# A change to a kernel

A Trainium2 kernel in Tile for eight cores. Each change is traced through the code before it is run; then its result is given, and at the end why.

## The inputs

From the reference program:

~~~python
kernel_name = 'mk_adj_preln_d1_adj_r2_899ddf'
_drawn_inputs = setup_float32
def setup_float32(seed: int=0):
    np.random.seed(seed)
    _w = jnp.asarray
    def _rec_inputs():
        import jax
        import jax.numpy as jnp
        _gk = jax.random.key(0)
        x = 7.22e-05 + 1 * jax.random.normal(jax.random.fold_in(_gk, 1), (4096, 512), jnp.float32)
        _a = jax.random.bernoulli(jax.random.fold_in(_gk, 2), 0.000976562, (4096, 4096))
        _af = _a.astype(jnp.float32)
        adj = _af
        return (x, adj)
    x, adj = _rec_inputs()
    def _L0_gnn_setup():
        import jax, jax.numpy as jnp
        import numpy as np
        N = 4096
        D = 512
        key = jax.random.key(0)
        ks = jax.random.split(key, 13)
        w_scale = 1.0 / np.sqrt(D)
        inp = {'query': jax.random.normal(ks[0], (N, D), dtype=jnp.float32), 'key': jax.random.normal(ks[1], (N, D), dtype=jnp.float32), 'value': jax.random.normal(ks[2], (N, D), dtype=jnp.float32), 'adj_matrix': jax.random.randint(ks[3], (N, N), 0, 2).astype(jnp.float32), 'Wq': jax.random.normal(ks[4], (D, D), dtype=jnp.float32) * w_scale, 'bq': jax.random.normal(ks[5], (D,), dtype=jnp.float32) * 0.01, 'Wk': jax.random.normal(ks[6], (D, D), dtype=jnp.float32) * w_scale, 'bk': jax.random.normal(ks[7], (D,), dtype=jnp.float32) * 0.01, 'Wv': jax.random.normal(ks[8], (D, D), dtype=jnp.float32) * w_scale, 'bv': jax.random.normal(ks[9], (D,), dtype=jnp.float32) * 0.01, 'Wm': jax.random.normal(ks[10], (D, D), dtype=jnp.float32) * w_scale, 'bm': jax.random.normal(ks[11], (D,), dtype=jnp.float32) * 0.01}
        return inp
    _L0_gnn_all = _L0_gnn_setup()
    _L0_gnn_in = {k: v for k, v in _L0_gnn_all.items() if k in ('key', 'value', 'Wq', 'bq', 'Wk', 'bk', 'Wv', 'bv', 'Wm', 'bm')}
    del _L0_gnn_all
    return {'x': x, 'adj': adj, 'L0_gnn_key': _L0_gnn_in['key'], 'L0_gnn_value': _L0_gnn_in['value'], 'L0_gnn_Wq': _L0_gnn_in['Wq'], 'L0_gnn_bq': _L0_gnn_in['bq'], 'L0_gnn_Wk': _L0_gnn_in['Wk'], 'L0_gnn_bk': _L0_gnn_in['bk'], 'L0_gnn_Wv': _L0_gnn_in['Wv'], 'L0_gnn_bv': _L0_gnn_in['bv'], 'L0_gnn_Wm': _L0_gnn_in['Wm'], 'L0_gnn_bm': _L0_gnn_in['bm']}
def setup_float32(seed=0):
    import zlib
    import numpy as np
    out = dict(_drawn_inputs(seed))
    spreads = {}
    factors = {'L0_gnn_bq': 45.838, 'L0_gnn_bk': 64.0, 'L0_gnn_bv': 6.794, 'L0_gnn_bm': 6.348}
    for name, (base, spread) in spreads.items():
        noise = np.random.default_rng([zlib.crc32(name.encode()), seed]).standard_normal(out[name].shape)
        drawn = base * np.exp(spread * noise) if base else spread * noise
        out[name] = jnp.asarray(drawn.astype(out[name].dtype))
    for name, factor in factors.items():
        out[name] = (out[name] * factor).astype(out[name].dtype)
    return out
def setup_inputs():
    return {k: jnp.asarray(v).astype(jnp.bfloat16) for k, v in setup_float32(0).items()}
~~~

## The kernel

This version passes the check below.

~~~python
import contextlib
import ml_dtypes
import numpy as np
import concourse.bass as bass
from concourse import mybir
CORES = ("core_a", "core_b", "hbm")
def input_shard_spec():
    return {
        "x": (CORES, None),
        "adj": (CORES, None),
        "L0_gnn_Wv": (None, ("core_a", "core_b")),
        "L0_gnn_Wm": ("hbm", None),
    }
def kernel(tc, ins, outs):
    nc = tc.nc
    bf = mybir.dt.bfloat16
    f32 = mybir.dt.float32
    ALU = mybir.AluOpType
    ACT = mybir.ActivationFunctionType
    ENG = mybir.EngineType
    P = 128
    N, D = 4096, 512
    NB = 4
    DC = D // P
    W = 1024
    NJ = N // W
    MC = N // P
    H = 256
    DOWN, UP = 1e-9, 1e9
    QS = DOWN / 64.0
    TINY = 1e-5 * DOWN
    u16 = mybir.dt.uint16
    out = outs[0]
    x, adj = ins["x"], ins["adj"]
    key, value = ins["L0_gnn_key"], ins["L0_gnn_value"]
    Wq, bq = ins["L0_gnn_Wq"], ins["L0_gnn_bq"]
    Wk, bk = ins["L0_gnn_Wk"], ins["L0_gnn_bk"]
    Wv, bv = ins["L0_gnn_Wv"], ins["L0_gnn_bv"]
    Wm, bm = ins["L0_gnn_Wm"], ins["L0_gnn_bm"]
    eye = nc.inline_tensor(np.eye(P, dtype=ml_dtypes.bfloat16), name="eye")
    ALL = {ENG.PE, ENG.SP, ENG.Pool, ENG.DVE, ENG.Activation}
    with contextlib.ExitStack() as st:
        const = st.enter_context(tc.sbuf_pool(name="const", bufs=1))
        work = st.enter_context(tc.sbuf_pool(name="work", bufs=2))
        zpool = st.enter_context(tc.sbuf_pool(name="zpool", bufs=3))
        ps_s = st.enter_context(tc.psum_pool(name="ps_s", bufs=1))
        ps_u = st.enter_context(tc.psum_pool(name="ps_u", bufs=2))
        ps_m = st.enter_context(tc.psum_pool(name="ps_m", bufs=2))
        st.enter_context(tc.manual_schedule(engines=ALL))
        def ctile(shape, dt, name, tag=None):
            return const.tile(shape, dt, name=name, tag=tag or name)
        turn = [0]
        def two_banks(shape):
            turn[0] ^= 1
            return ps_s.tile(shape, f32, name=f"ps{turn[0]}")
        x_sb = ctile([P, NB, D], bf, "x_sb")
        xr = x[:, :].rearrange("(b p) d -> p b d", p=P)
        Wq_sb = ctile([P, DC, D], bf, "Wq_sb")
        Wk_sb = ctile([P, DC, D], bf, "Wk_sb")
        Wqr = Wq[:, :].rearrange("(c p) d -> p c d", p=P)
        Wkr = Wk[:, :].rearrange("(c p) d -> p c d", p=P)
        nc.sync.dma_start(out=Wq_sb[:, 0:2, :], in_=Wqr[:, 0:2, :])
        nc.scalar.dma_start(out=Wk_sb[:, 0:2, :], in_=Wkr[:, 0:2, :])
        nc.sync.dma_start(out=x_sb[:, 0:2, :], in_=xr[:, 0:2, :])
        for c in (2, 3):
            nc.scalar.dma_start(out=Wk_sb[:, c, :], in_=Wkr[:, c, :])
            nc.sync.dma_start(out=Wq_sb[:, c, :], in_=Wqr[:, c, :])
        ident = ctile([P, P], bf, "ident")
        nc.gpsimd.dma_start(out=ident[:], in_=eye[:, :])
        bcol = [ctile([P, DC], bf, f"bcol{i}") for i in range(3)]
        bm_bc = ctile([P, D], bf, "bm_bc")
        def load_bias(i, t):
            with nc.allow_non_contiguous_dma(reason="bias columns"):
                nc.gpsimd.dma_start(out=bcol[i][:], in_=t[:].rearrange("(c p) -> p c", p=P))
        load_bias(0, bq)
        load_bias(1, bk)
        keyT = [ctile([P, DC, W], bf, f"keyT{j}") for j in range(NJ)]
        adj_sb = [ctile([P, N], bf, f"adj{b}") for b in range(NB)]
        def load_key(i):
            nc.sync.dma_start_transpose(out=keyT[i // 2][:, :, (i % 2) * 512:(i % 2 + 1) * 512],
                                        in_=key[i * 512:(i + 1) * 512, :])
        def load_adj(b, j):
            js = slice(j * W, (j + 1) * W)
            nc.sync.dma_start(out=adj_sb[b][:, js], in_=adj[b * P:(b + 1) * P, js])
        nc.sync.dma_start(out=x_sb[:, 2:4, :], in_=xr[:, 2:4, :])
        for j in range(NJ):
            load_key(2 * j)
            if j:
                load_adj(0, j)
            load_key(2 * j + 1)
            if not j:
                load_adj(0, j)
            load_adj(1, j)
            if j == 1:
                load_adj(2, 0)
        val = [ctile([P, 8, D], bf, f"val{j}") for j in range(4)]
        WmT = ctile([P, DC, H], bf, "WmT")
        Wv_sb = ctile([P, DC, P], bf, "Wv_sb")
        def load_val(j, eng=nc.sync):
            eng.dma_start(out=val[j][:], in_=value[j * W:(j + 1) * W, :].rearrange("(c p) d -> p c d", p=P))
        nc.sync.dma_start_transpose(out=WmT[:], in_=Wm[:, :])
        nc.sync.dma_start(out=Wv_sb[:], in_=Wv[:, :].rearrange("(c p) d -> p c d", p=P))
        nc.sync.dma_start(out=adj_sb[2][:, W:], in_=adj[2 * P:3 * P, W:])
        load_val(0)
        warm = ctile([P, 512], bf, "warm")
        nc.vector.memset(warm[:], 0.0)
        eps = ctile([P, 1], f32, "eps")
        nc.vector.memset(eps[:], 1e-5)
        for i in range(9):
            pw = ps_u.tile([P, 512], f32, name="pu")
            nc.tensor.matmul(pw[:], warm[:, 0:P], warm[:], start=True, stop=True)
        stats = ctile([P, NB, 6], f32, "stats")
        mv = ctile([P, NB, 2], f32, "mv")
        rstd = ctile([P, NB], f32, "rstd")
        nmr = ctile([P, NB], f32, "nmr")
        hT = ctile([P, DC, D], bf, "hT")
        def norm_stats(h2):
            bs = slice(2 * h2, 2 * h2 + 2)
            for b in (2 * h2, 2 * h2 + 1):
                nc.vector.bn_stats(out=stats[:, b, :], in_=x_sb[:, b, :])
            for b in (2 * h2, 2 * h2 + 1):
                nc.vector.bn_aggr(out=mv[:, b, :], in_=stats[:, b, :])
            nc.scalar.activation(rstd[:, bs], mv[:, bs, 1], ACT.Sqrt, bias=eps[:])
        def norm_apply(h2):
            bs = slice(2 * h2, 2 * h2 + 2)
            nc.vector.reciprocal(rstd[:, bs], rstd[:, bs])
            nc.vector.scalar_tensor_tensor(out=nmr[:, bs], in0=mv[:, bs, 0], scalar=-1.0, in1=rstd[:, bs],
                                           op0=ALU.mult, op1=ALU.mult)
            hs = []
            for b in (2 * h2, 2 * h2 + 1):
                h = work.tile([P, D], bf, name="h")
                nc.scalar.activation(h[:], x_sb[:, b, :], ACT.Relu, bias=nmr[:, b:b + 1], scale=rstd[:, b:b + 1])
                hs.append(h)
            return hs
        def flip(b, h, copy):
            pt = ps_m.tile([P, D], bf, name="pt")
            for c in range(DC):
                nc.tensor.transpose(pt[:, c * P:(c + 1) * P], h[:, c * P:(c + 1) * P], ident[:])
            copy(hT[:, :, b * P:(b + 1) * P], pt[:].rearrange("p (c n) -> p c n", c=DC))
        norm_stats(0)
        h01 = norm_apply(0)
        A = ctile([P, DC, D], bf, "A", "A")
        pa = [two_banks([P, 2, D]) for _ in range(2)]
        def a_part(c, d):
            nc.tensor.matmul(pa[d // 2][:, d % 2, :], Wq_sb[:, c, d * P:(d + 1) * P], Wk_sb[:, c, :],
                             start=c == 0, stop=c == DC - 1)
        for c in (0, 1):
            for d in range(DC):
                a_part(c, d)
        bq_bc = ctile([P, DC, P], bf, "bq_bc")
        nc.vector.tensor_copy(bq_bc[:], bcol[0][:, :].unsqueeze(2).to_broadcast([P, DC, P]))
        for d in range(DC):
            a_part(2, d)
        for d in range(DC):
            a_part(3, d)
            if d % 2 == 1:
                nc.vector.tensor_copy(A[:, d - 1, :], pa[d // 2][:, 0, :])
                nc.scalar.copy(A[:, d, :], pa[d // 2][:, 1, :])
        flip(0, h01[0], nc.vector.tensor_copy)
        flip(1, h01[1], nc.scalar.copy)
        pc = ps_m.tile([P, 12], f32, name="pt")
        for d in range(DC):
            for c in range(DC):
                nc.tensor.matmul(pc[:, d:d + 1], Wk_sb[:, c, d * P:(d + 1) * P], bcol[0][:, c:c + 1], start=c == 0, stop=c == DC - 1)
        for d in range(DC):
            for c in range(DC):
                nc.tensor.matmul(pc[:, 4 + d:5 + d], Wq_sb[:, c, d * P:(d + 1) * P], bcol[1][:, c:c + 1], start=c == 0, stop=c == DC - 1)
        for c in range(DC):
            nc.tensor.matmul(pc[:, 8:9], bq_bc[:, c, :], bcol[1][:, c:c + 1], start=c == 0, stop=c == DC - 1)
        bqk = ctile([P, 9], f32, "bqk")
        nc.vector.tensor_scalar(bqk[:], pc[:, 0:9], QS, None, op0=ALU.mult)
        wcol = ctile([P, DC], bf, "wcol")
        nc.vector.tensor_copy(wcol[:], pc[:, 4:8])
        qkT = ctile([P, DC, D], bf, "qkT")
        cst = ctile([P, NB], f32, "cst")
        def query(h2, dve):
            ns = slice(h2 * 2 * P, (h2 + 1) * 2 * P)
            pb = ps_m.tile([P, 2], f32, name="pt")
            for b in (0, 1):
                for c in range(DC):
                    nc.tensor.matmul(pb[:, b:b + 1], hT[:, c, ns.start + b * P:ns.start + (b + 1) * P], wcol[:, c:c + 1],
                                     start=c == 0, stop=c == DC - 1)
            nc.scalar.activation(cst[:, 2 * h2:2 * h2 + 2], pb[:], ACT.Identity, bias=bqk[:, 8:9], scale=QS)
            pq = [(ps_m if d % 2 else ps_u).tile([P, 2 * P], f32, name="pt" if d % 2 else "pu") for d in range(DC)]
            for d in range(DC):
                for c in range(DC):
                    nc.tensor.matmul(pq[d][:], A[:, c, d * P:(d + 1) * P], hT[:, c, ns], start=c == 0, stop=c == DC - 1)
                if dve and d % 2 == 0:
                    nc.vector.tensor_scalar(qkT[:, d, ns], pq[d][:], QS, bqk[:, d:d + 1], op0=ALU.mult, op1=ALU.add)
                else:
                    nc.scalar.activation(qkT[:, d, ns], pq[d][:], ACT.Identity, bias=bqk[:, d:d + 1], scale=QS)
        zb = [None] * NB
        mx = ctile([P, NB, NJ], f32, "mx")
        nm = ctile([P, NB], bf, "nm")
        sm = ctile([P, NB, NJ], f32, "sm")
        rinv = ctile([P, NB], f32, "rinv")
        def scores(b, j, how=None, between=None):
            if j == 0:
                zb[b] = zpool.tile([P, N], bf, name="zb") if b < 3 else ctile([P, N], bf, "z3", "keyT0")
            ps = two_banks([P, W])
            for half in range(2):
                hs = slice(half * 512, (half + 1) * 512)
                for c in range(DC):
                    nc.tensor.matmul(ps[:, hs], qkT[:, c, b * P:(b + 1) * P], keyT[j][:, c, hs],
                                     start=c == 0, stop=c == DC - 1)
            if between:
                between()
            js = slice(j * W, (j + 1) * W)
            s = work.tile([P, W], bf, name="s", bufs=5)
            if how == "dve":
                nc.vector.scalar_tensor_tensor(out=s[:], in0=ps[:], scalar=cst[:, b:b + 1], in1=adj_sb[b][:, js],
                                               op0=ALU.add, op1=ALU.mult)
            else:
                nc.scalar.activation(s[:], ps[:], ACT.Identity, bias=cst[:, b:b + 1])
                eng = nc.gpsimd if how == "pool" else nc.vector
                eng.tensor_tensor(out=s[:], in0=s[:], in1=adj_sb[b][:, js], op=ALU.mult)
            pending.append((b, j, s))
            advance()
        pending = []
        halves = []
        def advance(lag=1):
            new = None
            if len(pending) > lag:
                b, j, t = pending.pop(0)
                m = work.tile([P, W], bf, name="m", bufs=3)
                nc.vector.tensor_scalar(m[:].bitcast(u16), t[:].bitcast(u16), 0x7FFF, None, op0=ALU.bitwise_and)
                new = (b, j, t, m)
            if halves:
                masked()
            if new:
                nc.vector.tensor_scalar(new[3][:], new[3][:], TINY, None, op0=ALU.is_lt)
                halves.append(new)
        def masked():
            b, j, t, m = halves.pop(0)
            js = slice(j * W, (j + 1) * W)
            nc.vector.tensor_tensor_reduce(out=zb[b][:, js], in0=t[:], in1=m[:], scale=UP,
                                           scalar=-3e38 if j == 0 else mx[:, b, j - 1:j],
                                           op0=ALU.subtract, op1=ALU.max, accum_out=mx[:, b, j:j + 1])
            if j == NJ - 1:
                nc.vector.tensor_scalar(nm[:, b:b + 1], mx[:, b, NJ - 1:NJ], -1.0, None, op0=ALU.mult)
        probs_T = [ctile([P, MC, P], bf, f"PT{i}") for i in range(NB)]
        def expo(b, j):
            js = slice(j * W, (j + 1) * W)
            nc.scalar.activation(zb[b][:, js], zb[b][:, js], ACT.Exp, bias=nm[:, b:b + 1], accum_out=sm[:, b, j:j + 1])
            nc.sync.dma_start_transpose(out=probs_T[b][:, j * 8:(j + 1) * 8, :], in_=zb[b][:, js])
        def norm_sum(b):
            nc.vector.reduce_sum(rinv[:, b:b + 1], sm[:, b, :], axis=mybir.AxisListType.X)
            nc.vector.reciprocal(rinv[:, b:b + 1], rinv[:, b:b + 1])
        norm_stats(1)
        query(0, True)
        h23 = norm_apply(1)
        scores(0, 0)
        def flips():
            flip(2, h23[0], nc.scalar.copy)
            flip(3, h23[1], nc.scalar.copy)
        scores(1, 0, "pool", flips)
        load_bias(2, bv)
        nc.gpsimd.dma_start(out=bm_bc[:], in_=bm[:].partition_broadcast(P))
        scores(0, 1)
        query(1, False)
        scores(1, 1, "pool")
        scores(2, 0, "pool")
        scores(0, 2)
        spare = ctile([P, 1], f32, "spare")
        nc.scalar.activation(spare[:], eps[:], ACT.Exp)
        scores(1, 2, "pool")
        scores(0, 3)
        advance(0)
        scores(1, 3)
        advance(0)
        advance(0)
        share = ctile([P, H + 2], bf, "share")
        shares = ctile([P, 8, H + 2], bf, "shares", "adj0")
        pb = ps_m.tile([P, H], f32, name="pt")
        for c in range(DC):
            nc.tensor.matmul(pb[:], Wv_sb[:, c, :], WmT[:, c, :], start=c == 0, stop=c == DC - 1)
        nc.scalar.copy(share[:, 0:H], pb[:])
        pb = ps_m.tile([P, 2], f32, name="pt")
        for k in range(2):
            for c in range(DC):
                nc.tensor.matmul(pb[:, k:k + 1], WmT[:, c, k * P:(k + 1) * P], bcol[2][:, c:c + 1], start=c == 0, stop=c == DC - 1)
        nc.scalar.copy(share[:, H:], pb[:])
        with tc.collective(replica_groups=[list(range(8))], shared_outs=[shares[:]], sems=1) as cc:
            inc = cc.remote_dma_broadcast_einops(shares[:], share[:], remote_sem=cc.sems[0], repeat="R p f -> S p R f")
            cc.wait_inc(cc.sems[0], inc, acquire=[shares[:]])
        nc.gpsimd.dma_start(out=adj_sb[3][:], in_=adj[3 * P:4 * P, :])
        scores(2, 1, "pool")
        expo(0, 0)
        expo(0, 1)
        scores(2, 2, "dve")
        expo(0, 2)
        scores(2, 3, "pool")
        expo(0, 3)
        load_val(1)
        load_val(2)
        load_val(3)
        expo(1, 0)
        scores(3, 0, "pool")
        expo(1, 1)
        scores(3, 1, "dve")
        expo(1, 2)
        scores(3, 2, "pool")
        expo(1, 3)
        scores(3, 3, "dve")
        expo(2, 0)
        advance(0)
        advance(0)
        expo(2, 1)
        expo(2, 2)
        expo(2, 3)
        for j in range(NJ):
            expo(3, j)
        every = [ctile([P, 8, D], bf, f"every{b}", f"adj{b + 1}") for b in range(3)]
        last = ctile([P, 8, D], bf, "last", "keyT1")
        outr = out[:, :].rearrange("(r b p) f -> b p r f", r=8, p=P)
        outl = out[:, :].rearrange("(r b p) f -> b p r f", r=8, p=64)
        def attend_first(b):
            uT = work.tile([P, DC, P], bf, name="uT128")
            pu = [ps_u.tile([P, P], f32, name="pu") for _ in range(2)] + [ps_m.tile([P, P], f32, name="pt") for _ in range(2)]
            for m in range(MC):
                for i in range(DC):
                    nc.tensor.matmul(pu[i][:], val[m // 8][:, m % 8, i * P:(i + 1) * P], probs_T[b][:, m, :],
                                     start=m == 0, stop=m == MC - 1)
            for i in range(DC):
                nc.vector.tensor_copy(uT[:, i, :], pu[i][:])
            return uT
        def attend(b, n0, n, engines, after=()):
            uT = work.tile([P, DC, n], bf, name=f"uT{n}")
            for i in range(DC):
                pu = ps_u.tile([P, n], f32, name="pu")
                for m in range(MC):
                    nc.tensor.matmul(pu[:], val[m // 8][:, m % 8, i * P:(i + 1) * P], probs_T[b][:, m, n0:n0 + n],
                                     start=m == 0, stop=m == MC - 1)
                if engines[i] == "v":
                    nc.vector.tensor_copy(uT[:, i, :], pu[:])
                else:
                    nc.scalar.copy(uT[:, i, :], pu[:])
                if i < len(after) and after[i]:
                    after[i]()
            return uT
        def rows(b, p0, n, uT, n0):
            po = ps_m.tile([P, 2, H], f32, name="pt")[p0:p0 + n]
            for c in range(DC):
                nc.tensor.matmul(po, uT[:, c, n0:n0 + n], shares[:, 2 * c:2 * c + 2, 0:H], start=c == 0, stop=c == DC - 1)
            mine = work.tile([P, D], bf, name="mine")[p0:p0 + n]
            nc.vector.scalar_tensor_tensor(out=mine, in0=po.rearrange("p a f -> p (a f)"), scalar=rinv[p0:p0 + n, b:b + 1],
                                           in1=xb[p0:p0 + n, b, :], op0=ALU.mult, op1=ALU.add)
            return mine
        xb = ctile([P, NB, D], bf, "xb", "A")
        brow = ctile([P, D], f32, "brow", "Wq_sb")
        col_bc = ctile([P, 2, 2, P], bf, "col_bc", "bq_bc")
        nc.gpsimd.tensor_copy(col_bc[:], shares[:, 0:2, H:].unsqueeze(3).to_broadcast([P, 2, 2, P]))
        uT0 = attend_first(0)
        pb = ps_m.tile([P, D], f32, name="pt")
        for k in range(4):
            nc.tensor.matmul(pb[:, k * P:(k + 1) * P], col_bc[:, k // 2, k % 2, :], ident[:], start=True, stop=True)
        nc.vector.tensor_tensor(out=brow[:], in0=pb[:], in1=bm_bc[:], op=ALU.add)
        for b in range(NB):
            nc.gpsimd.tensor_tensor(out=xb[:, b, :], in0=x_sb[:, b, :], in1=brow[:], op=ALU.add)
        for b in range(NB):
            norm_sum(b)
        m0 = []
        uT1 = attend(1, 0, P, "ssss", (lambda: m0.append(rows(0, 0, P, uT0, 0)),))
        m0 = m0[0]
        with tc.collective(replica_groups=[list(range(8))], shared_outs=[e[:] for e in every + [last]], sems=5) as cc:
            def send(k, dst, mine):
                inc = cc.remote_dma_broadcast_einops(dst, mine, remote_sem=cc.sems[k], repeat="R p f -> S p R f")
                cc.wait_inc(cc.sems[k], inc, acquire=[dst])
            def out_block(b, m):
                send(b, every[b][:], m)
                nc.sync.dma_start(out=outr[b], in_=every[b][:])
            def out_rows(b, uT):
                out_block(b, rows(b, 0, P, uT, 0))
            def out_half(i, uT):
                m = rows(3, i * 64, 64, uT, 0)
                send(3 + i, last[i * 64:i * 64 + 64], m)
                nc.sync.dma_start(out=outl[6 + i], in_=last[i * 64:i * 64 + 64])
            out_block(0, m0)
            out_rows(1, uT1)
            uT2 = attend(2, 0, P, "ssss")
            uT3 = attend(3, 0, 64, "ssss", (lambda: out_rows(2, uT2),))
            uT4 = attend(3, 64, 64, "ssss", (lambda: out_half(0, uT3),))
            out_half(1, uT4)
~~~

## The check

Each version is built for the chip and then run in the instruction-level simulator with its race detector on. The run must end, and the outputs must be finite and agree with the reference within bounds. A version can fail by a data race, a semaphore race, a deadlock, NaN or inf, wrong values, a read of memory that it has not written, or a refusal by the build. The simulator fills memory that was never written with NaN and refuses most reads of bytes that still belong to an earlier tile. Tile gives a tile its slot at its first write; tiles of one tag take their slots in the order in which the code first writes them, while other ready work may be reordered; a deadlock over slots is found when the kernel is built. The race detector takes semaphore waits and drains, with what follows from them, as order. Queue order serves between TensorE's matmuls and transposes, except in the row-tile case below; on another engine it does not order a compute instruction's write after an earlier compute instruction's read, whatever the distance. It also counts as data races, when nothing orders them, two engines on one PSUM bank and 32-partition quadrant, reads included; two matmuls from different row tiles of one tiling mode into one bank and quadrant; and two Pool instructions in which different Q7 cores both read or both write the same 16 partitions, the cores being counted from each operand's start partition. A wait on an engine's compute instruction covers its earlier compute instructions. Most reads of SBUF or PSUM bytes last written under another tensor's name are refused, padding included.

## Change 1, to the kernel above

~~~diff
--- before.py
+++ after.py
@@ -8,6 +8,7 @@
     return {
         "x": (CORES, None),
         "adj": (CORES, None),
+        "L0_gnn_Wk": (None, CORES),
         "L0_gnn_Wv": (None, ("core_a", "core_b")),
         "L0_gnn_Wm": ("hbm", None),
     }
@@ -26,6 +27,8 @@
     NJ = N // W
     MC = N // P
     H = 256
+    E = D // 8
+    GROUPS = [list(range(8))]
     DOWN, UP = 1e-9, 1e9
     QS = DOWN / 64.0
     TINY = 1e-5 * DOWN
@@ -56,136 +59,149 @@
         x_sb = ctile([P, NB, D], bf, "x_sb")
         xr = x[:, :].rearrange("(b p) d -> p b d", p=P)
         Wq_sb = ctile([P, DC, D], bf, "Wq_sb")
-        Wk_sb = ctile([P, DC, D], bf, "Wk_sb")
+        Wk_sb = ctile([P, DC, E], bf, "Wk_sb")
         Wqr = Wq[:, :].rearrange("(c p) d -> p c d", p=P)
-        Wkr = Wk[:, :].rearrange("(c p) d -> p c d", p=P)
-        nc.sync.dma_start(out=Wq_sb[:, 0:2, :], in_=Wqr[:, 0:2, :])
-        nc.scalar.dma_start(out=Wk_sb[:, 0:2, :], in_=Wkr[:, 0:2, :])
-        nc.sync.dma_start(out=x_sb[:, 0:2, :], in_=xr[:, 0:2, :])
-        for c in (2, 3):
-            nc.scalar.dma_start(out=Wk_sb[:, c, :], in_=Wkr[:, c, :])
-            nc.sync.dma_start(out=Wq_sb[:, c, :], in_=Wqr[:, c, :])
-        ident = ctile([P, P], bf, "ident")
-        nc.gpsimd.dma_start(out=ident[:], in_=eye[:, :])
         bcol = [ctile([P, DC], bf, f"bcol{i}") for i in range(3)]
         bm_bc = ctile([P, D], bf, "bm_bc")
-        def load_bias(i, t):
+        ident = ctile([P, P], bf, "ident")
+        partA = ctile([P, DC + 1, E], bf, "partA")
+        A = ctile([P, DC + 1, 8, E], bf, "A")
+        warm = ctile([P, 512], bf, "warm")
+        eps = ctile([P, 1], f32, "eps")
+        def load_bias(i, t, eng=nc.gpsimd):
             with nc.allow_non_contiguous_dma(reason="bias columns"):
-                nc.gpsimd.dma_start(out=bcol[i][:], in_=t[:].rearrange("(c p) -> p c", p=P))
-        load_bias(0, bq)
-        load_bias(1, bk)
+                eng.dma_start(out=bcol[i][:], in_=t[:].rearrange("(c p) -> p c", p=P))
+        nc.sync.dma_start(out=x_sb[:, 0, :], in_=xr[:, 0, :])
+        nc.scalar.dma_start(out=Wk_sb[:], in_=Wk[:, :].rearrange("(c p) d -> p c d", p=P))
+        nc.sync.dma_start(out=Wq_sb[:, 0:2, :], in_=Wqr[:, 0:2, :])
+        load_bias(0, bq, nc.scalar)
+        nc.sync.dma_start(out=Wq_sb[:, 2:4, :], in_=Wqr[:, 2:4, :])
+        nc.sync.dma_start(out=x_sb[:, 1, :], in_=xr[:, 1, :])
+        nc.sync.dma_start(out=x_sb[:, 2:4, :], in_=xr[:, 2:4, :])
         keyT = [ctile([P, DC, W], bf, f"keyT{j}") for j in range(NJ)]
         adj_sb = [ctile([P, N], bf, f"adj{b}") for b in range(NB)]
         def load_key(i):
             nc.sync.dma_start_transpose(out=keyT[i // 2][:, :, (i % 2) * 512:(i % 2 + 1) * 512],
                                         in_=key[i * 512:(i + 1) * 512, :])
-        def load_adj(b, j):
+        def load_adj(b, j, eng=nc.sync):
             js = slice(j * W, (j + 1) * W)
-            nc.sync.dma_start(out=adj_sb[b][:, js], in_=adj[b * P:(b + 1) * P, js])
-        nc.sync.dma_start(out=x_sb[:, 2:4, :], in_=xr[:, 2:4, :])
+            eng.dma_start(out=adj_sb[b][:, js], in_=adj[b * P:(b + 1) * P, js])
+        val = [ctile([P, 8, D], bf, f"val{j}") for j in range(4)]
+        WmT = ctile([P, DC, H], bf, "WmT")
+        Wv_sb = ctile([P, DC, P], bf, "Wv_sb")
+        def load_val(j, eng=nc.sync):
+            eng.dma_start(out=val[j][:], in_=value[j * W:(j + 1) * W, :].rearrange("(c p) d -> p c d", p=P))
+        nc.vector.memset(warm[:], 0.0)
+        nc.vector.memset(eps[:], 1e-5)
+        nc.vector.memset(partA[:, DC, :], 0.0)
+        def heat(n):
+            for i in range(n):
+                pw = ps_u.tile([P, 512], f32, name="pu")
+                nc.tensor.matmul(pw[:], warm[:, 0:P], warm[:], start=True, stop=True)
+        stats = ctile([P, NB, 6], f32, "stats")
+        mv = ctile([P, NB, 2], f32, "mv")
+        rstd = ctile([P, NB], f32, "rstd")
+        nmr = ctile([P, NB], f32, "nmr")
+        hT = ctile([P, DC, D], bf, "hT")
+        def norm(bs):
+            n = slice(bs[0], bs[-1] + 1)
+            for b in bs:
+                nc.vector.bn_stats(out=stats[:, b, :], in_=x_sb[:, b, :])
+            for b in bs:
+                nc.vector.bn_aggr(out=mv[:, b, :], in_=stats[:, b, :])
+            nc.scalar.activation(rstd[:, n], mv[:, n, 1], ACT.Sqrt, bias=eps[:])
+            nc.vector.reciprocal(rstd[:, n], rstd[:, n])
+            nc.vector.scalar_tensor_tensor(out=nmr[:, n], in0=mv[:, n, 0], scalar=-1.0, in1=rstd[:, n],
+                                           op0=ALU.mult, op1=ALU.mult)
+            hs = []
+            for b in bs:
+                h = work.tile([P, D], bf, name="h", bufs=4)
+                nc.vector.tensor_scalar(h[:], x_sb[:, b, :], rstd[:, b:b + 1], nmr[:, b:b + 1], op0=ALU.mult, op1=ALU.add)
+                hs.append(h)
+            return hs
+        def flip(b, h, dve):
+            pt = ps_m.tile([P, D], bf, name="pt")
+            for c in range(DC):
+                nc.tensor.transpose(pt[:, c * P:(c + 1) * P], h[:, c * P:(c + 1) * P], ident[:])
+            to, at = hT[:, :, b * P:(b + 1) * P], pt[:].rearrange("p (c n) -> p c n", c=DC)
+            if dve:
+                nc.vector.tensor_scalar(to, at, 0.0, None, op0=ALU.max)
+            else:
+                nc.scalar.activation(to, at, ACT.Relu)
+        with tc.collective(replica_groups=GROUPS, shared_outs=[A[:]], sems=1) as cc:
+            nc.gpsimd.dma_start(out=ident[:], in_=eye[:, :])
+            load_bias(1, bk)
+            heat(9)
+            h0 = norm([0])
+            pa = [two_banks([P, 2, D]) for _ in range(2)]
+            pc = ps_m.tile([P, 12], f32, name="pt")
+            for half in range(2):
+                for d in range(DC):
+                    for c in (2 * half, 2 * half + 1):
+                        nc.tensor.matmul(pa[d // 2][:, d % 2, 0:E], Wq_sb[:, c, d * P:(d + 1) * P], Wk_sb[:, c, :],
+                                         start=c == 0, stop=c == DC - 1)
+                if half == 0:
+                    for k in range(2):
+                        for c in range(DC):
+                            nc.tensor.matmul(pc[k * E:(k + 1) * E, 0:1], Wk_sb[:, c, :], bcol[0][:, c:c + 1],
+                                             start=c == 0, stop=c == DC - 1)
+                    nc.scalar.copy(partA[:, DC, 0:1], pc[:, 0:1])
+            nc.vector.tensor_copy(partA[:, 0:2, :], pa[0][:, :, 0:E])
+            nc.scalar.copy(partA[:, 2:4, :], pa[1][:, :, 0:E])
+            inc = cc.remote_dma_broadcast_einops(A[:], partA[:], remote_sem=cc.sems[0], repeat="R p c e -> S p c R e")
+            cc.wait_inc(cc.sems[0], inc, acquire=[A[:]])
+        load_adj(0, 0, nc.scalar)
+        load_adj(1, 0, nc.scalar)
+        bq_bc = ctile([P, DC, P], bf, "bq_bc")
+        nc.gpsimd.tensor_copy(bq_bc[:], bcol[0][:, :].unsqueeze(2).to_broadcast([P, DC, P]))
+        h1 = norm([1])
+        heat(3)
+        flip(0, h0[0], True)
+        flip(1, h1[0], False)
+        pc = ps_u.tile([P, 8], f32, name="pu")
+        for d in range(DC):
+            for c in range(DC):
+                nc.tensor.matmul(pc[:, d:d + 1], Wq_sb[:, c, d * P:(d + 1) * P], bcol[1][:, c:c + 1], start=c == 0, stop=c == DC - 1)
+        for c in range(DC):
+            nc.tensor.matmul(pc[:, 4:5], bq_bc[:, c, :], bcol[1][:, c:c + 1], start=c == 0, stop=c == DC - 1)
+        wcol = ctile([P, DC], bf, "wcol")
+        nc.vector.tensor_copy(wcol[:], pc[:, 0:4])
+        bqk = ctile([P, DC + 1], f32, "bqk")
+        nc.vector.tensor_scalar(bqk[:, DC:], pc[:, 4:5], QS, None, op0=ALU.mult)
+        h23 = norm([2, 3])
+        heat(3)
+        for k in range(2):
+            ks = slice(k * E, (k + 1) * E)
+            nc.vector.tensor_scalar(bqk[ks, 0:DC], A[ks, DC, k::2, 0], QS, None, op0=ALU.mult)
         for j in range(NJ):
             load_key(2 * j)
             if j:
                 load_adj(0, j)
             load_key(2 * j + 1)
-            if not j:
-                load_adj(0, j)
-            load_adj(1, j)
-            if j == 1:
+            if j:
+                load_adj(1, j)
+            if j == 2:
                 load_adj(2, 0)
-        val = [ctile([P, 8, D], bf, f"val{j}") for j in range(4)]
-        WmT = ctile([P, DC, H], bf, "WmT")
-        Wv_sb = ctile([P, DC, P], bf, "Wv_sb")
-        def load_val(j, eng=nc.sync):
-            eng.dma_start(out=val[j][:], in_=value[j * W:(j + 1) * W, :].rearrange("(c p) d -> p c d", p=P))
+        load_adj(2, 1)
         nc.sync.dma_start_transpose(out=WmT[:], in_=Wm[:, :])
         nc.sync.dma_start(out=Wv_sb[:], in_=Wv[:, :].rearrange("(c p) d -> p c d", p=P))
-        nc.sync.dma_start(out=adj_sb[2][:, W:], in_=adj[2 * P:3 * P, W:])
+        nc.sync.dma_start(out=adj_sb[2][:, 2 * W:], in_=adj[2 * P:3 * P, 2 * W:])
         load_val(0)
-        warm = ctile([P, 512], bf, "warm")
-        nc.vector.memset(warm[:], 0.0)
-        eps = ctile([P, 1], f32, "eps")
-        nc.vector.memset(eps[:], 1e-5)
-        for i in range(9):
-            pw = ps_u.tile([P, 512], f32, name="pu")
-            nc.tensor.matmul(pw[:], warm[:, 0:P], warm[:], start=True, stop=True)
-        stats = ctile([P, NB, 6], f32, "stats")
-        mv = ctile([P, NB, 2], f32, "mv")
-        rstd = ctile([P, NB], f32, "rstd")
-        nmr = ctile([P, NB], f32, "nmr")
-        hT = ctile([P, DC, D], bf, "hT")
-        def norm_stats(h2):
-            bs = slice(2 * h2, 2 * h2 + 2)
-            for b in (2 * h2, 2 * h2 + 1):
-                nc.vector.bn_stats(out=stats[:, b, :], in_=x_sb[:, b, :])
-            for b in (2 * h2, 2 * h2 + 1):
-                nc.vector.bn_aggr(out=mv[:, b, :], in_=stats[:, b, :])
-            nc.scalar.activation(rstd[:, bs], mv[:, bs, 1], ACT.Sqrt, bias=eps[:])
-        def norm_apply(h2):
-            bs = slice(2 * h2, 2 * h2 + 2)
-            nc.vector.reciprocal(rstd[:, bs], rstd[:, bs])
-            nc.vector.scalar_tensor_tensor(out=nmr[:, bs], in0=mv[:, bs, 0], scalar=-1.0, in1=rstd[:, bs],
-                                           op0=ALU.mult, op1=ALU.mult)
-            hs = []
-            for b in (2 * h2, 2 * h2 + 1):
-                h = work.tile([P, D], bf, name="h")
-                nc.scalar.activation(h[:], x_sb[:, b, :], ACT.Relu, bias=nmr[:, b:b + 1], scale=rstd[:, b:b + 1])
-                hs.append(h)
-            return hs
-        def flip(b, h, copy):
-            pt = ps_m.tile([P, D], bf, name="pt")
-            for c in range(DC):
-                nc.tensor.transpose(pt[:, c * P:(c + 1) * P], h[:, c * P:(c + 1) * P], ident[:])
-            copy(hT[:, :, b * P:(b + 1) * P], pt[:].rearrange("p (c n) -> p c n", c=DC))
-        norm_stats(0)
-        h01 = norm_apply(0)
-        A = ctile([P, DC, D], bf, "A", "A")
-        pa = [two_banks([P, 2, D]) for _ in range(2)]
-        def a_part(c, d):
-            nc.tensor.matmul(pa[d // 2][:, d % 2, :], Wq_sb[:, c, d * P:(d + 1) * P], Wk_sb[:, c, :],
-                             start=c == 0, stop=c == DC - 1)
-        for c in (0, 1):
-            for d in range(DC):
-                a_part(c, d)
-        bq_bc = ctile([P, DC, P], bf, "bq_bc")
-        nc.vector.tensor_copy(bq_bc[:], bcol[0][:, :].unsqueeze(2).to_broadcast([P, DC, P]))
-        for d in range(DC):
-            a_part(2, d)
-        for d in range(DC):
-            a_part(3, d)
-            if d % 2 == 1:
-                nc.vector.tensor_copy(A[:, d - 1, :], pa[d // 2][:, 0, :])
-                nc.scalar.copy(A[:, d, :], pa[d // 2][:, 1, :])
-        flip(0, h01[0], nc.vector.tensor_copy)
-        flip(1, h01[1], nc.scalar.copy)
-        pc = ps_m.tile([P, 12], f32, name="pt")
-        for d in range(DC):
-            for c in range(DC):
-                nc.tensor.matmul(pc[:, d:d + 1], Wk_sb[:, c, d * P:(d + 1) * P], bcol[0][:, c:c + 1], start=c == 0, stop=c == DC - 1)
-        for d in range(DC):
-            for c in range(DC):
-                nc.tensor.matmul(pc[:, 4 + d:5 + d], Wq_sb[:, c, d * P:(d + 1) * P], bcol[1][:, c:c + 1], start=c == 0, stop=c == DC - 1)
-        for c in range(DC):
-            nc.tensor.matmul(pc[:, 8:9], bq_bc[:, c, :], bcol[1][:, c:c + 1], start=c == 0, stop=c == DC - 1)
-        bqk = ctile([P, 9], f32, "bqk")
-        nc.vector.tensor_scalar(bqk[:], pc[:, 0:9], QS, None, op0=ALU.mult)
-        wcol = ctile([P, DC], bf, "wcol")
-        nc.vector.tensor_copy(wcol[:], pc[:, 4:8])
         qkT = ctile([P, DC, D], bf, "qkT")
         cst = ctile([P, NB], f32, "cst")
-        def query(h2, dve):
+        def query(h2):
             ns = slice(h2 * 2 * P, (h2 + 1) * 2 * P)
             pb = ps_m.tile([P, 2], f32, name="pt")
             for b in (0, 1):
                 for c in range(DC):
                     nc.tensor.matmul(pb[:, b:b + 1], hT[:, c, ns.start + b * P:ns.start + (b + 1) * P], wcol[:, c:c + 1],
                                      start=c == 0, stop=c == DC - 1)
-            nc.scalar.activation(cst[:, 2 * h2:2 * h2 + 2], pb[:], ACT.Identity, bias=bqk[:, 8:9], scale=QS)
+            nc.scalar.activation(cst[:, 2 * h2:2 * h2 + 2], pb[:], ACT.Identity, bias=bqk[:, DC:], scale=QS)
             pq = [(ps_m if d % 2 else ps_u).tile([P, 2 * P], f32, name="pt" if d % 2 else "pu") for d in range(DC)]
             for d in range(DC):
                 for c in range(DC):
-                    nc.tensor.matmul(pq[d][:], A[:, c, d * P:(d + 1) * P], hT[:, c, ns], start=c == 0, stop=c == DC - 1)
-                if dve and d % 2 == 0:
+                    nc.tensor.matmul(pq[d][:], A[:, c, 2 * d:2 * d + 2, :].rearrange("p r e -> p (r e)"), hT[:, c, ns], start=c == 0, stop=c == DC - 1)
+                if d % 2 == 0:
                     nc.vector.tensor_scalar(qkT[:, d, ns], pq[d][:], QS, bqk[:, d:d + 1], op0=ALU.mult, op1=ALU.add)
                 else:
                     nc.scalar.activation(qkT[:, d, ns], pq[d][:], ACT.Identity, bias=bqk[:, d:d + 1], scale=QS)
@@ -194,17 +210,19 @@
         nm = ctile([P, NB], bf, "nm")
         sm = ctile([P, NB, NJ], f32, "sm")
         rinv = ctile([P, NB], f32, "rinv")
-        def scores(b, j, how=None, between=None):
+        def bank_half(ps, b, j, half):
+            hs = slice(half * 512, (half + 1) * 512)
+            for c in range(DC):
+                nc.tensor.matmul(ps[:, hs], qkT[:, c, b * P:(b + 1) * P], keyT[j][:, c, hs],
+                                 start=c == 0, stop=c == DC - 1)
+        def scores(b, j, how=None):
+            ps = two_banks([P, W])
+            bank_half(ps, b, j, 0)
+            bank_half(ps, b, j, 1)
+            masks(b, j, ps, how)
+        def masks(b, j, ps, how=None):
             if j == 0:
                 zb[b] = zpool.tile([P, N], bf, name="zb") if b < 3 else ctile([P, N], bf, "z3", "keyT0")
-            ps = two_banks([P, W])
-            for half in range(2):
-                hs = slice(half * 512, (half + 1) * 512)
-                for c in range(DC):
-                    nc.tensor.matmul(ps[:, hs], qkT[:, c, b * P:(b + 1) * P], keyT[j][:, c, hs],
-                                     start=c == 0, stop=c == DC - 1)
-            if between:
-                between()
             js = slice(j * W, (j + 1) * W)
             s = work.tile([P, W], bf, name="s", bufs=5)
             if how == "dve":
@@ -246,29 +264,28 @@
         def norm_sum(b):
             nc.vector.reduce_sum(rinv[:, b:b + 1], sm[:, b, :], axis=mybir.AxisListType.X)
             nc.vector.reciprocal(rinv[:, b:b + 1], rinv[:, b:b + 1])
-        norm_stats(1)
-        query(0, True)
-        h23 = norm_apply(1)
-        scores(0, 0)
-        def flips():
-            flip(2, h23[0], nc.scalar.copy)
-            flip(3, h23[1], nc.scalar.copy)
-        scores(1, 0, "pool", flips)
+        query(0)
+        flip(2, h23[0], True)
+        flip(3, h23[1], False)
+        query(1)
+        spare = ctile([P, 1], f32, "spare")
+        nc.scalar.activation(spare[:], eps[:], ACT.Exp)
+        pair = [two_banks([P, W]) for _ in range(2)]
+        for half in range(2):
+            for b in range(2):
+                bank_half(pair[b], b, 0, half)
+        masks(0, 0, pair[0])
+        masks(1, 0, pair[1], "pool")
         load_bias(2, bv)
         nc.gpsimd.dma_start(out=bm_bc[:], in_=bm[:].partition_broadcast(P))
         scores(0, 1)
-        query(1, False)
         scores(1, 1, "pool")
-        scores(2, 0, "pool")
         scores(0, 2)
-        spare = ctile([P, 1], f32, "spare")
-        nc.scalar.activation(spare[:], eps[:], ACT.Exp)
         scores(1, 2, "pool")
+        scores(2, 0)
+        scores(2, 1, "pool")
         scores(0, 3)
-        advance(0)
-        scores(1, 3)
-        advance(0)
-        advance(0)
+        scores(1, 3, "pool")
         share = ctile([P, H + 2], bf, "share")
         shares = ctile([P, 8, H + 2], bf, "shares", "adj0")
         pb = ps_m.tile([P, H], f32, name="pt")
@@ -280,11 +297,10 @@
             for c in range(DC):
                 nc.tensor.matmul(pb[:, k:k + 1], WmT[:, c, k * P:(k + 1) * P], bcol[2][:, c:c + 1], start=c == 0, stop=c == DC - 1)
         nc.scalar.copy(share[:, H:], pb[:])
-        with tc.collective(replica_groups=[list(range(8))], shared_outs=[shares[:]], sems=1) as cc:
+        with tc.collective(replica_groups=GROUPS, shared_outs=[shares[:]], sems=1) as cc:
             inc = cc.remote_dma_broadcast_einops(shares[:], share[:], remote_sem=cc.sems[0], repeat="R p f -> S p R f")
             cc.wait_inc(cc.sems[0], inc, acquire=[shares[:]])
         nc.gpsimd.dma_start(out=adj_sb[3][:], in_=adj[3 * P:4 * P, :])
-        scores(2, 1, "pool")
         expo(0, 0)
         expo(0, 1)
         scores(2, 2, "dve")
@@ -362,7 +378,7 @@
         m0 = []
         uT1 = attend(1, 0, P, "ssss", (lambda: m0.append(rows(0, 0, P, uT0, 0)),))
         m0 = m0[0]
-        with tc.collective(replica_groups=[list(range(8))], shared_outs=[e[:] for e in every + [last]], sems=5) as cc:
+        with tc.collective(replica_groups=GROUPS, shared_outs=[e[:] for e in every + [last]], sems=5) as cc:
             def send(k, dst, mine):
                 inc = cc.remote_dma_broadcast_einops(dst, mine, remote_sem=cc.sems[k], repeat="R p f -> S p R f")
                 cc.wait_inc(cc.sems[k], inc, acquire=[dst])
~~~

### Trace

1. The diff, in order.
   - `input_shard_spec`: `L0_gnn_Wk` is sharded by columns over `CORES`; `E` = 64 and `GROUPS` are added.
   - Loads: `Wk_sb` becomes [128,4,64], new `partA` [128,5,64], `A` becomes [128,5,8,64]; `x_sb`, `Wq_sb`, `bcol0` move between queues.
   - `norm_stats`/`norm_apply` become `norm`, with `h` at bufs=4; Relu moves into `flip`.
   - A first collective over `A`, one semaphore; `pa` banks use columns 0:64; `pc` is split in two.
   - `bq_bc` moves to gpsimd; `bqk` is [128,5], filled from `pc` and from `A`.
   - Key and adjacency loads are reordered; `query` reads `A` by rank pairs.
   - `scores` is split into `bank_half` and `masks`; the score sequence is reordered, and three `advance(0)` calls go.
   - `scores(2, 1, "pool")` moves ahead of the share collective; the last collective only takes `GROUPS`.

2. Space. Large `const` tiles: `keyT`, `adj`, `val`, `PT` take 131072 B. From `x_sb` to `eps`: 4096+4096+512+24+1024+256+640+5120+1024+4 = 16796. The other const tiles come to 13164. `work`: h 4096, s 10240, m 6144, uT128 2048, uT64 1024, mine 2048 = 25600. `zpool` 24576. The sum is 211208, with about 280 B of padding to 32 B. The limit is about 208 KiB, and growth over the passing code is about 100 B (Wk −3584, A +1024, partA +640, h +2048). It fits.

3. Is the `A` layout right? `pa[d // 2][:, d % 2, 0:E]` holds row d·128+p against 64 local Wk columns. `"R p c e -> S p c R e"` puts rank R at `A[:, c, R, :]`. For d=0 the query reads ranks 0 and 1, columns 0..127; for d=3 ranks 6 and 7, columns 384..511. Rank equals shard index, as the output view `r=8` and `x` by `CORES` already need. The layout holds.

4. Does `bqk` get the right column? `pc[k * E:(k + 1) * E, 0:1]` writes the same 64 values on partitions 0-63 and 64-127. `A[ks, DC, k::2, 0]` for k=1 gives ranks 1,3,5,7; rank 2d+1 holds columns d·128+64+e, which is partition 64+e of chunk d. Column 4 comes from `pc[:, 4:5]`. All five columns are written before `query(0)`. Start partitions 0 and 64 match on both sides. Correct, with one extra bf16 rounding.

5. Is any sent byte unwritten? `partA[:, DC, :]` is zeroed by the memset and column 0 overwritten by ScalarE; chunks 0:2 come from VectorE and 2:4 from ScalarE. All 5·64 are covered, and Tile orders the memset before the copy.

6. PSUM. `ps_s` has two tags of two banks, `ps_u` two banks and `ps_m` two: eight in all. Each bank of `pa` holds one open group across the two halves, so a start flag clears no other group. The `pc` groups on 0-63 and 64-127 lie in different quadrants, and both use all 128 rows, so no row tiles differ. The Trainium skill's PSUM page says the clear covers only the quadrants written. No conflict here.

7. Can the first collective or the slots block? PE order is heat, `pa`/`pc`, heat, flips, second `pc`, heat, query. The heat tiles that reuse the slot of `pc` need only the two VectorE reads, which stand before `norm([2, 3])`. VectorE's `bqk[ks, 0:DC]` waits for the broadcast, which needs `partA`. No cycle is seen.

8. `pair` takes ps1 and ps0 (turn is back at 0 after `pa`). Both are fully written by the two halves before `masks` reads them, and `scores(0, 1)` takes ps1 again after ScalarE's read. This closes.

9. The removed `advance(0)` calls: is every chunk masked before its `expo`? The order of `masks` is 0:(0,0), 1:(1,0), 2:(0,1), 3:(1,1), 4:(0,2), 5:(1,2), 6:(2,0), 7:(2,1), 8:(0,3), 9:(1,3).
   - Item 0: pending has one entry, `len(pending) > lag` is false, and nothing happens.
   - Item 1: entry 0 is popped; `halves` is empty, so no `masked()`; `halves` = [0].
   - Item 2: entry 1 is popped, `masked()` handles 0, and `halves` = [1].
   - Item 5: entry 4 is popped, `masked()` handles 3.
   - Item 9: entry 8 is popped, `masked()` handles 7; then `halves` = [8], pending = [9].

10. So after `scores(1, 3, "pool")` chunk (0,3) is not yet masked. Does anything before `expo(0, 0)` flush it? The share matmuls, the collective and the `adj_sb[3]` load call no `advance`. The old `scores(2, 1, "pool")` there and the three flushes are gone.

11. `expo(0, 0)` reads `bias=nm[:, b:b + 1]` with b=0. The only writer of `nm` is in `masked()`, under `if j == NJ - 1`. With chunks 0 to 7 masked, no j=3 chunk has passed, so no column of `nm` has been written at all. The next `masked()` comes in `scores(2, 2, "dve")`, after `expo(0, 0)` and `expo(0, 1)`. A later write in code order is no producer for an earlier read, so no dependency can repair it.

12. The remaining expos: by `expo(0, 2)` item 8 is masked and `nm` column 0 exists. Item 9 is masked in `scores(2, 3, "pool")`, ahead of `expo(1, 0)`. Only the first two expos are early. Their `zb[0]` chunks are masked, so the `nm` operand alone is unwritten.

13. Weighing. The layout, the banks and the new collective should hold. The read of `nm[:, 0:1]` by `expo(0, 0)` before its first write is certain on every schedule, since program order itself places it so. NaN would follow in the exponentials, but the unwritten read is met first. The forecast is a failure by a read of memory never written.

Verdict before the run: it reads memory that it has not written, or goes out of bounds (chance of passing: 3 in 100).

### Result

The version read memory that it had not written, or went out of bounds.

~~~text
concourse.bass_interp.WorkerFailure: Worker process crashed during simulation: 1 (exit code 1), 2 (exit code 1), 3 (exit code 1), 4 (exit code 1), 5 (exit code 1), 6 (exit code 1), 7 (exit code 1), 8 (exit code 1)
Worker 1 raised RuntimeError: Attempt to read data for sbuf tensor nm_313 (id: 47) accessed memory that's uninitialized
(The other workers' errors are in this exception's `raised`, and on stderr.)
~~~

## Trying a fix

Step 11 found it: `nm_313` is the tile `nm`, whose column 0 `expo(0, 0)` reads with no writer ahead. A flush must supply it; one `advance(0)` after `scores(1, 3, "pool")` pops (1,3) and masks (0,3), as step 9 leaves `halves` = [8].

~~~diff
--- before.py
+++ after.py
@@ -287,4 +287,5 @@
         scores(0, 3)
         scores(1, 3, "pool")
+        advance(0)
         share = ctile([P, H + 2], bf, "share")
         shares = ctile([P, 8, H + 2], bf, "shares", "adj0")
~~~

The added call masks item 8, so `nm[:, 0:1]` precedes both early reads. `scores(2, 2, "dve")` then masks item 9 ahead of `expo(1, 0)`; (2,3) is masked in `scores(3, 1, "dve")`, and the two last flushes still drain (3,2) and (3,3). No more than two `m` tiles wait, and no space is added. The residual risk is a later race or wrong value that the stop hid. Chance of passing: 88 in 100.

The patched version passed the check.

The pass confirms the cause (simulator only, not run on a chip). The patch cures the fault and keeps the whole change; it gives up one chunk of lag, the wait of (1,3) for the next `scores`. "A flush must supply it" is false: `scores(2, 2, "dve")` moved ahead of `expo(0, 0)` would pop (1,3) and mask (0,3) too (not run).

## Why change 1 failed

The rule is Tile's, and the message agrees with it: of the writes to its bytes, Tile by itself orders a read after the earlier ones, not after later ones. The passing kernel was protected twice: by three `advance(0)` calls, and by `scores(2, 1, "pool")`, which alone would have masked (0,3) before `expo(0, 0)`. A chip would be harmed too: `expo(0, 0)` and `expo(0, 1)` would use stale SBUF bytes as the shift, the other chunks of that row block the real one.

The trace in hindsight. The forecast was right. Steps 9 to 11 decided it, and their hand run of the lag recounts. The space total of 211208 B and the growth of about 100 B also recount.

One item of step 1 is false: `x_sb` and `Wq_sb` do not change queue, since before and after they load on `nc.sync` and are only split and ordered differently. `bcol0` moves from `nc.gpsimd` to `nc.scalar`, and the first chunks of `adj_sb[0]` and `adj_sb[1]` move from `nc.sync` to `nc.scalar`. The forecast does not rest on it.

The `A` layout, banks, slots and first collective of steps 2 to 8 are unchanged in the patched version, so they hold in the simulator; that settles nothing for a chip.

To carry over. When calls that drain a software-lagged queue are removed or the calls that feed it are reordered, run the queue by hand up to the first consumer and check that the entry which writes its operand has left the queue's last stage. Here (0,3) had left `pending` but still stood in `halves`, and `nm` is written only by `masked()`.
